# A change to a kernel

A Trainium2 kernel in raw Bass. Each change is traced through the code before it is run; then its result is given, and at the end why.

## The inputs

From the reference program:

~~~python
kernel_name = 'mk_perceiver_d1_seqx_r2_258c3a'
~~~

The reference program's inputs, by name, type and shape:

~~~text
x: float32 [16, 64, 512]
ctx_1024: float32 [16, 1601, 512]
mask_BxSxS2_ik1: int32 [16, 64, 1601]
L0_xattn_gamma: float32 [512]
L0_xattn_beta: float32 [512]
L0_attn_W_qkv: float32 [1536, 512]
L0_attn_W_out: float32 [512, 512]
L0_ffn_router_w: float32 [8, 512]
L0_ffn_expert_w1: float32 [8, 2048, 512]
L0_ffn_expert_w2: float32 [8, 512, 2048]
~~~

## The kernel

This version passes the check below. Parts that the changes do not touch are left out, as marked.

~~~python
from contextlib import ExitStack
import concourse.bass as bass
from concourse import mybir
ALU = mybir.AluOpType
ACT = mybir.ActivationFunctionType
AX = mybir.AxisListType
F32 = mybir.dt.float32
F32R = mybir.dt.float32r
I32 = mybir.dt.int32
P = 128
BATCH, SEQ, D = 16, 64, 512
T = 1601
TILES = BATCH * SEQ // P
KC = D // P
BLK = 512
CHUNKS = -(-T // P)
T_REST = T - (CHUNKS - 1) * P
NBLK = -(-T // BLK)
EXPERTS, FFN = 8, 2048
FB = FFN // BLK
FC = FFN // P
WB, WBLK = 2 * FB, KC * BLK
TOP_K = 2
TOKENS = TILES * P
SLOTS = (TOP_K * TOKENS + EXPERTS * (P - 1)) // P
ROOM = TOKENS // P + 1
PLACES = EXPERTS * ROOM
ROW = 16
WIDTHS = (288, 320, 288, 272, 256, 248, 240, 240)
MORE = 15
WIDEST = max(WIDTHS)
KINDS = WIDTHS + (P,)
LAG = 2
RING = 4
UP_BANKS = 3
TURN = 7
SCALE = float(D) ** -0.5
EPS = 1e-5
MASKED = -9000000000000000.0
LIMIT = 2.0 ** 53
HUGE = 3.0e38
GUESS = float(0x5F3759DF)
NEWTON = 3
C_ID, C_TRI, C_ONE, C_ME, C_SPARE, C_EXP = 0, P, 2 * P, 3 * P, 3 * P + 1, 3 * P + 2
C_ROOM = C_EXP + EXPERTS
C_SLOT = C_ROOM + EXPERTS
C_END = C_SLOT + SLOTS * EXPERTS
LOADED_TURNED = 3
PV_ORDER = [NBLK - 1] + list(range(NBLK - 1))
BANKS = 4
RESTS = 3
LAST = TILES - 1
def fill_order():
    for which in ("wq", "wk", "m"):
        for n in range(KC):
            yield which, 0, n
    for kind in ("xq", "rest0", "rest1", "qr"):
        yield kind, 0, 0
    for which in ("wv", "vo"):
        for n in range(KC):
            yield which, 0, n
    for kind in ("xq", "rest0", "rest1"):
        yield kind, 1, 0
    for r in range(1, TILES):
        for n in range(NBLK):
            yield "p", r - 1, n
        for kind, t in (("logit", r - 3), ("xn", r - 2), ("qr", r), ("rank", r - 3), ("g", r - 2), ("s", r - 2),
                        ("u", r - 2), ("pt", r - 2), ("out", r - 2), ("xq", r + 1), ("rest0", r + 1),
                        ("rest1", r + 1), ("xr", r - 2)):
            if 0 <= t < TILES:
                yield kind, t, 0
    for n in range(NBLK):
        yield "p", LAST, n
    for kind, t in (("logit", LAST - 2), ("xn", LAST - 1), ("rank", LAST - 2), ("g", LAST - 1), ("u", LAST - 1),
                    ("s", LAST - 1), ("xn", LAST), ("g", LAST), ("pt", LAST - 1), ("s", LAST), ("out", LAST - 1),
                    ("u", LAST), ("pt", LAST), ("xr", LAST - 1), ("out", LAST), ("logit", LAST - 1), ("xr", LAST),
                    ("logit", LAST), ("rank", LAST - 1), ("rank", LAST)):
        yield kind, t, 0
FILLS = list(fill_order())
FILL = {key: i for i, key in enumerate(FILLS)}
def by_act(kind, t, n):
    if kind == "xn":
        return t != LAST
    return n % 2 == 0 if kind in ("wq", "wk", "m") else kind not in ("out", "qr", "logit", "rank", "pt")
ACTS = [by_act(kind, t, n) for kind, t, n in FILLS]
def filled_at(kind, t, n=0):
    return FILL[kind, t, n] + 1
def copied_at(kind, t, n=0):
    i = FILL[kind, t, n]
    return ACTS[i], ACTS[:i + 1].count(ACTS[i])
def bank_at(kind, t, n=0):
    return NBLK + FILL[kind, t, n] % BANKS
def bank_before(kind, t, n=0):
    i = FILL[kind, t, n]
    return copied_at(*FILLS[i - BANKS]) if i >= BANKS else None
def scored_at(j, blk):
    return j * (NBLK - 1) + blk + 1
def summed_at(j, blk):
    return j * NBLK + PV_ORDER.index(blk) + 1
class Steps:
    def __init__(self, engine, semaphore):
        self.engine, self.semaphore, self.before, self.n = engine, semaphore, 0, 0
    def then_next(self, instruction):
        instruction.then_inc(self.semaphore, 1)
        self.n += 1
        self.engine.wait_ge(self.semaphore, self.before + self.n)
    def enter(self, turn, per_turn):
        self.start = self.before + self.n
        self.before, self.n, self.per_turn = turn * per_turn + self.start, 0, per_turn
    def leave(self, turns):
        assert self.n == self.per_turn, self.n
        self.before, self.n = self.start + turns * self.per_turn, 0
def tiles_in(width):
    return [(a, min(P, width - a)) for a in range(0, width, P)]
PER_CHUNK = [FC] * len(KINDS)
PER_BLOCK = [WB] * len(KINDS)
PER_TILE = [len(tiles_in(width)) for width in KINDS]
PER_THIRD = [[int(len(tiles_in(width)) > t) for width in KINDS] for t in range(3)]
PER_TURNED = [2 * int(width > 2 * P) for width in KINDS]
PER_TURNED_TILE = [len(tiles_in(width)) * int(width > 2 * P) for width in KINDS]
class Window:
    def __init__(self, kind, turn=None):
        self.kind, self.turn, self.width = kind, turn, KINDS[kind]
        self.tiles = tiles_in(self.width)
        self.turned = self.width > 2 * P
        self.par, self.ring = kind % 2, kind % 3
    def at(self, per_window, k=0):
        base = sum(per_window[:self.kind]) + k
        return base if self.turn is None else self.turn * per_window[self.kind] + base
STATIC = [Window(kind) for kind in range(EXPERTS)]
def block_due(w, c):
    if c % 2:
        return None
    if c < 8:
        return w, 4 + c // 2
    return (w + 1, c // 2 - 4) if w + 1 < EXPERTS else None
def yb_of(w, t):
    return (w.at(PER_TILE, t)) % 2 if w.turn is None else 0
def y_bank(w, t):
    return UP_BANKS + 2 * w.par + t
def y_free(w):
    same = [v for v in STATIC[:w.kind] if not v.turned and (w.turned or v.par == w.par)]
    return same[-1].at(PER_TILE, len(same[-1].tiles)) if same else 0
def build(nc, x, ctx_in, ctx_turned, mask, gamma, beta, w_qkv, w_out, w_router, w1, w2, consts, acc):
    tokens_x = nc.dram_tensor("tokens_x", (TOKENS + P, D), F32, kind="Internal").ap()
    slots_m = nc.dram_tensor("slots_m", (PLACES * P, ROW), F32, kind="Internal").ap()
    with ExitStack() as stack:
        def sb(name, shape, dt=F32):
            return stack.enter_context(nc.sbuf_tensor(name, shape, dt))
        def sem(name):
            return stack.enter_context(nc.semaphore(name))
        res = sb("res", [P, TILES * D])
        cst = sb("cst", [P, C_END])
        small = sb("small", [P, 64])
        route = sb("route", [P, 1400])
        zeros = sb("zeros", [P, D])
        row_no = sb("row_no", [P, PLACES], I32)[:]
        with nc.sbuf_tensor("arena", [P, 45704], F32) as arena:
            pass
        with (nc.sbuf_tensor("before_b", [P, 13312], F32), nc.sbuf_tensor("w_raw_b", [P, 2, WBLK], F32) as w_raw_b,
              nc.sbuf_tensor("before_a", [P, 8192], F32), nc.sbuf_tensor("w_raw_a", [P, 6, WBLK], F32) as w_raw_a):
            pass
        high_c = sb("high_c", [P, 2, WBLK], F32R)
        h_ring = sb("h_ring", [P, RING, 2, WIDEST], F32R)
        yT = sb("yT", [P, KC, WIDEST])
        sb("gap", [P, 256])
        high_a = sb("high_a", [P, 2, WBLK], F32R)
        yb_space = sb("yb_space", [P, 2 * D])
        low_b = sb("low_b", [P, 2, WBLK], F32R)
        high_b = sb("high_b", [P, 4, WBLK], F32R)
        low_a = sb("low_a", [P, 6, WBLK], F32R)
        rows_space = sb("rows_space", [P, 3, D])
        sb("rows_end", [P, 128])
        xT = sb("xT", [P, 2, 2, KC * WIDEST], F32R)
        hid = sb("hid", [P, 2, WIDEST])
        sb("arena_end", [P, 392])
        def view(at, *dims):
            n = 1
            for d in dims:
                n *= d
            a = arena[:, at:at + n]
            if len(dims) == 2:
                a = a.rearrange("p (a b) -> p a b", a=dims[0])
            if len(dims) == 3:
                a = a.rearrange("p (a b c) -> p a b c", a=dims[0], b=dims[1])
            return a
        ident = cst[:, C_ID:C_ID + P]
        before_me = cst[:, C_TRI:C_TRI + P]
        ones = cst[:, C_ONE:C_ONE + P]
        me = cst[:, C_ME:C_ME + 1]
        spare = cst[:, C_SPARE:C_SPARE + 1]
        expert_key = cst[:, C_EXP:C_EXP + EXPERTS]
        room_at = cst[:, C_ROOM:C_ROOM + EXPERTS]
        slot_no = cst[:, C_SLOT:C_END].rearrange("p (s e) -> p s e", e=EXPERTS)
        scores_w = view(0, KC, D)
        values_w = view(2048, KC, D)
        nobody = view(4096, PLACES, ROW)
        xn = arena[:, 4096:4608]
        xnT = view(4608, KC, P)
        gT = view(5120, KC, P)
        uu = arena[:, 5632:6144]
        xr = [arena[:, 6144 + i * D:6144 + (i + 1) * D] for i in range(2)]
        xrT = view(7168, KC, P)
        pr = arena[:, 7680:7680 + P]
        prT = arena[:, 7808:7808 + P]
        rw_sb = view(7936, KC, EXPERTS)
        mask_sb = arena[:, 8192:8192 + T].bitcast(I32)
        bound = arena[:, 9793:9793 + T]
        prob = arena[:, 11394:11394 + T]
        prob_by_row = prob[:, 0:T - T_REST].rearrange("q (b p c) -> q b c p", p=P, c=BLK // P)
        ctxb = [view(13312 + i * 4096, 2, 4, D) for i in range(NBLK - 1)]
        ctxT = [view(25600 + i * 4096, 2, KC, BLK) for i in range(NBLK - 1)]
        raw_q, raw_k = [view(17408 + i * WBLK, KC, D) for i in range(2)]
        turned_q, turned_k = [view(21504 + i * WBLK, KC, D) for i in range(2)]
        raw_v, raw_out, turned_v = raw_q, raw_k, turned_q
        probT = view(37888, CHUNKS, P)
        xqT = view(39552, KC, P)
        xq = arena[:, 40064:40064 + D]
        att = arena[:, 40576:40576 + D]
        gam = arena[:, 41088:41088 + D]
        bet = arena[:, 41600:41600 + D]
        ctxT_rest = view(42112, 2, KC, T_REST)
        rest = [view(42632 + i * 2 * D, 2, D) for i in range(RESTS)]
        yb = [yb_space[:, i * D:(i + 1) * D] for i in range(2)]
        xg = [rows_space[:, t, :] for t in range(3)]
        xT_parts = [[xT[:, par, part, :].rearrange("p (k t) -> p k t", k=KC) for part in range(2)] for par in range(2)]
        w_raw = [w_raw_a[:, j, :] for j in range(6)] + [w_raw_b[:, j, :] for j in range(2)]
        w_low = [low_a[:, j, :] for j in range(6)] + [low_b[:, j, :] for j in range(2)]
        w_high = ([high_a[:, j, :] for j in range(2)] + [high_b[:, j, :] for j in range(4)]
# ... lines 230 to 237 left out
        def rt(*dims):
            n = dims[0] * (dims[1] if len(dims) == 2 else 1)
            a = route[:, at[0]:at[0] + n]
            at[0] += n
            return a.rearrange("p (a b) -> p a b", a=dims[0]) if len(dims) == 2 else a
# ... lines 243 to 266 left out
        ps = stack.enter_context(nc.psum_tensor("ps", [P, 8 * BLK], F32))
        def bank(i, n=1):
            return ps[:, i * BLK:(i + n) * BLK]
# ... lines 270 to 284 left out
        pv_block = sem("pv_block")
# ... lines 286 to 305 left out
        w_high_ready, w_ready = sem("w_high_ready"), sem("w_ready")
# ... lines 307 to 314 left out
        def in_use(eng):
            return eng.value_load(used[0:1, :], min_val=0, max_val=MORE)
        def load_block(eng, e, j):
            w, n = (w2, j // 2) if j % 2 else (w1, j // 2)
            eng.dma_start(w_raw[j], w[bass.ds(e, 1), :, n * WBLK:(n + 1) * WBLK].rearrange("o p n -> p (o n)")
                          ).then_inc(raw_here[j], 16)
        def wait_past(eng, semaphore, value):
            if not isinstance(value, int) or value > 0:
                eng.wait_ge(semaphore, value)
        def tile_of(j):
            return res[:, j * D:(j + 1) * D]
        def runs(j):
            return 0 <= j < TILES
        def carry_waits(dve):
            dve.memset(small[:, 20:21], 0.0)
        def carry_pool_waits(pool, own, column=22):
            if not isinstance(own.before, int) or own.before + own.n >= 1:
                pool.wait_ge(own.semaphore, own.before + own.n)
            pool.tensor_tensor(small[:, column:column + 1], small[:, 21:22], small[:, 21:22], ALU.add
                               ).then_inc(own.semaphore, 1)
            own.n += 1
        def wait_copied(eng, kind, t, n=0):
            act, count = copied_at(kind, t, n)
            eng.wait_ge(copied[act], count)
        @block.sync
        def _(sp):
            def load_ctx(p, blk):
                if p >= 1:
                    sp.wait_ge(pv_block, summed_at(p - 1, blk))
                for b in range(2):
                    sp.dma_start(ctxb[blk][:, b, :, :],
                                 ctx_in[2 * p + b, blk * BLK:(blk + 1) * BLK, :].rearrange("(p c) d -> p c d", p=P)
                                 ).then_inc(ctx_here[blk], 16)
            def load_rest(p):
                if p >= RESTS:
                    sp.wait_ge(pv_block, summed_at(p - RESTS, NBLK - 1))
                for b in range(2):
                    sp.dma_start(rest[p % RESTS][0:T_REST, b, :], ctx_in[2 * p + b, (CHUNKS - 1) * P:T, :]
                                 ).then_inc(rest_here[p % RESTS], 16)
            def load_turned(p, blk):
                if p >= 1:
                    sp.wait_ge(scored, scored_at(p - 1, blk))
                for b in range(2):
                    sp.dma_start(ctxT[blk][:, b, :, :], ctx_turned[2 * p + b, :, LOADED_TURNED - 1 - blk, :, :]
                                 ).then_inc(ctxT_here[blk], 16)
            def load_mask(p):
                if p >= 1:
                    sp.wait_ge(bound_ready, p)
                sp.dma_start(mask_sb, mask[p * P:(p + 1) * P, :]).then_inc(mask_in, 16)
            def store_sum(t):
                act, count = copied_at("out", t)
                sp.wait_ge(copied[act], count)
                sp.dma_start(acc[t * P:(t + 1) * P, :], tile_of(t)).then_inc(acc_set, 16)
            def store_token(t):
                sp.wait_ge(xn2_ready, t + 1)
                sp.dma_start(tokens_x[t * P:(t + 1) * P, :], xr[t % 2]).then_inc(x_out[t % 2], 16)
# ... lines 371 to 445 left out
            def bounds(p):
                pool.wait_ge(mask_in, p * 16 + 16)
                if p >= 1:
                    wait_copied(pool, "qr", p - 1)
                carry_pool_waits(pool, own)
                pool.tensor_scalar(bound, mask_sb, 0, MASKED - LIMIT, ALU.is_equal, ALU.mult).then_inc(bound_ready, 1)
            def add_bias(j):
                pool.wait_ge(xq_ready, j + 1)
                carry_pool_waits(pool, own)
                pool.tensor_tensor(tile_of(j), tile_of(j), bet, ALU.add).then_inc(biased, 1)
            def places_kept(t):
                pool.wait_ge(sent, t * (16 * TOP_K))
                if t < TILES:
                    pool.tensor_tensor(small[:, 40 + t:41 + t], small[:, 21:22], small[:, 21:22], ALU.add
                                       ).then_inc(places_free, 1)
            def send(t):
                par = t % 2
                if t >= 1:
                    places_kept(t)
                pool.wait_ge(pos_ready, t + 1)
                carry_pool_waits(pool, own)
                for n in range(TOP_K):
                    where = bass.IndirectOffsetOnAxis(ap=pos[par][:, n:n + 1], axis=0)
                    pool.indirect_dma_start(out=slots_m, out_offset=where, in_=meta[par][:, n, :], in_offset=None
                                            ).then_inc(sent, 16)
# ... lines 471 to 489 left out
            def fetch(w, row):
                for t, (a, m) in enumerate(w.tiles):
                    pool.dma_start(ahead[w.ring][t][0:m, :], slots_m[bass.ds(row + a, m), :]).then_inc(m_here, 16)
                wait_past(pool, x_turned, w.at(PER_TILE))
                pool.wait_ge(m_here, w.at(PER_TILE, len(w.tiles)) * 16)
                for t, (a, m) in enumerate(w.tiles):
                    carry_pool_waits(pool, rows, 27)
                    pool.indirect_dma_start(
                        out=xg[t][0:m, :], out_offset=None, in_=tokens_x,
                        in_offset=bass.IndirectOffsetOnAxis(ap=ahead[w.ring][t].bitcast(I32)[0:m, 1:2], axis=0)
                    ).then_inc(x_here[t], 16)
            def add(w):
                for t, (a, m) in enumerate(w.tiles):
                    pool.wait_ge(y_ready, w.at(PER_TILE, t + 1))
                    carry_pool_waits(pool, own)
                    pool.indirect_dma_start(
                        out=acc, out_offset=bass.IndirectOffsetOnAxis(ap=ahead[w.ring][t].bitcast(I32)[0:m, 1:2], axis=0),
                        in_=yb[yb_of(w, t)][0:m, :], in_offset=None, compute_op=ALU.add).then_inc(added, 16)
                    pool.wait_ge(added, w.at(PER_TILE, t + 1) * 16)
# ... lines 509 to 534 left out
            def open_fill(kind, t, n=0):
                if (prev := bank_before(kind, t, n)) is not None:
                    act, count = prev
                    pe.wait_ge(copied[act], count)
                return bank(bank_at(kind, t, n))
            def turn_weights(kind, raw, hc):
                o = open_fill(kind, 0, hc)
                for k in range(KC):
                    mm = pe.transpose(o[:, k * P:(k + 1) * P], raw[:, k, hc * P:(hc + 1) * P], ident)
                mm.then_inc(filled, 1)
            def fold(kind, left, right):
                for m in range(KC):
                    o = open_fill(kind, 0, m)
                    for hc in range(KC):
                        mm = pe.matmul(o, left[:, hc, m * P:(m + 1) * P], right[:, hc, :],
                                       start=(hc == 0), stop=(hc == KC - 1))
                    mm.then_inc(filled, 1)
            def turn_rows(kind, t, rows):
                o = open_fill(kind, t)
                for k in range(KC):
                    mm = pe.transpose(o[:, k * P:(k + 1) * P], rows[:, k * P:(k + 1) * P], ident)
                mm.then_inc(filled, 1)
            def turn_query(p):
                pe.wait_ge(xq_ready, p + 1)
                turn_rows("xq", p, xq)
            def turn_rest(p):
                pe.wait_ge(rest_here[p % RESTS], p // RESTS * 32 + 32)
                for b in range(2):
                    o = open_fill(f"rest{b}", p)
                    for k in range(KC):
                        mm = pe.transpose(o[:, k * P:k * P + T_REST], rest[p % RESTS][0:T_REST, b, k * P:(k + 1) * P],
                                          ident[0:T_REST, 0:T_REST])
                    mm.then_inc(filled, 1)
            def scores(p, blk):
                if blk == 0:
                    wait_copied(pe, "xq", p)
                pe.wait_ge(ctxT_here[blk], p * 32 + 32)
                if p >= 1:
                    pe.wait_ge(masked, p * 2 if blk >= 2 else p * 2 - 1)
                for k in range(KC):
                    for b in range(2):
                        mm = pe.matmul(bank(blk)[64 * b:64 * b + 64, :], xqT[:, k, 64 * b:64 * b + 64],
                                       ctxT[blk][:, b, k, :], start=(k == 0), stop=(k == KC - 1))
                mm.then_inc(scored, 1)
            def rest_scores(p):
                wait_copied(pe, "rest1", p)
                o = open_fill("qr", p)
                for k in range(KC):
                    for b in range(2):
                        mm = pe.matmul(o[64 * b:64 * b + 64, 0:T_REST], xqT[:, k, 64 * b:64 * b + 64],
                                       ctxT_rest[:, b, k, :], start=(k == 0), stop=(k == KC - 1))
                mm.then_inc(filled, 1)
            def turn_prob(j):
                pe.wait_ge(exp_done, j + 1)
                for n, blk in enumerate(PV_ORDER):
                    o = open_fill("p", j, n)
                    for c in range(4 * blk, min(4 * blk + 4, CHUNKS)):
                        m = P if c < CHUNKS - 1 else T_REST
                        rows = prob_by_row[:, blk, c % 4, :] if blk < NBLK - 1 else prob[:, c * P:T]
                        mm = pe.transpose(o[0:m, (c % 4) * P:(c % 4 + 1) * P], rows, ident)
                    mm.then_inc(filled, 1)
# ... lines 596 to 613 left out
            def turn_first(t):
                pe.wait_ge(xn_ready, t + 1)
                turn_rows("xn", t, xn)
            def keys(t):
                wait_copied(pe, "xn", t)
                o = open_fill("g", t)
                for hc in range(KC):
                    for k in range(KC):
                        mm = pe.matmul(o[:, hc * P:(hc + 1) * P], scores_w[:, k, hc * P:(hc + 1) * P], xnT[:, k, :],
                                       start=(k == 0), stop=(k == KC - 1))
                mm.then_inc(filled, 1)
            def own_scores(t):
                wait_copied(pe, "g", t)
                o = open_fill("s", t)
                for k in range(KC):
                    mm = pe.matmul(o[:, 0:P], gT[:, k, :], xnT[:, k, :], start=(k == 0), stop=(k == KC - 1))
                mm.then_inc(filled, 1)
            def values(t):
                wait_copied(pe, "xn", t)
                o = open_fill("u", t)
                for k in range(KC):
                    mm = pe.matmul(o, xnT[:, k, :], values_w[:, k, :], start=(k == 0), stop=(k == KC - 1))
                mm.then_inc(filled, 1)
            def turn_own_probs(t):
                wait_copied(pe, "s", t)
                o = open_fill("pt", t)
                pe.transpose(o[:, 0:P], pr, ident).then_inc(filled, 1)
            def weigh(t):
                wait_copied(pe, "pt", t)
                wait_copied(pe, "u", t)
                o = open_fill("out", t)
                pe.matmul(o, prT, uu, start=True, stop=True).then_inc(filled, 1)
            def turn_second(t):
                pe.wait_ge(xn2_ready, t + 1)
                turn_rows("xr", t, xr[t % 2])
            def router(t):
                wait_copied(pe, "xr", t)
                if t == 0:
                    pe.wait_ge(rw_in, 16)
                o = open_fill("logit", t)
                for k in range(KC):
                    mm = pe.matmul(o[:, 0:EXPERTS], xrT[:, k, :], rw_sb[:, k, :], start=(k == 0), stop=(k == KC - 1))
                mm.then_inc(filled, 1)
            def ranks(t):
                par = t % 2
                pe.wait_ge(picked, t + 1)
                o = open_fill("rank", t)[:, 0:EXPERTS]
                pe.matmul(o, before_me, both[par], start=True, stop=False)
                pe.matmul(o, ones, cum[t], start=False, stop=True).then_inc(filled, 1)
# ... lines 663 to 746 left out
            def turn_x(w, t):
                a, m = w.tiles[t]
                pe.wait_ge(x_here[t], w.at(PER_THIRD[t], 1) * 16)
                wait_past(pe, x_ready, w.at(PER_TILE, t))
                for k in range(KC):
                    mm = pe.transpose(bank(TURN)[:, k * P:k * P + m], xg[t][0:m, k * P:(k + 1) * P], ident[0:m, 0:m])
                mm.then_inc(x_turned, 1)
            def turn_y(w, t):
                a, m = w.tiles[t]
                if t == 0:
                    pe.wait_ge(yT_by_act, w.at(PER_TURNED, 2))
                    pe.wait_ge(yT_by_dve, w.at(PER_TURNED, 2))
                else:
                    pe.wait_ge(y_ready, w.at(PER_TILE, t))
                for d in range(KC):
                    mm = pe.transpose(bank(TURN)[0:m, d * P:(d + 1) * P], yT[:, d, a:a + m], ident)
                mm.then_inc(y_turned, 1)
# ... lines 764 to 841 left out
            def copy_fill(kind, t, dst, n=0, shown=None):
                act.wait_ge(filled, filled_at(kind, t, n))
                o = bank(bank_at(kind, t, n))
                act.copy(dst, shown(o) if shown else o).then_inc(copied[True], 1)
            def by_chunk(o):
                return o.rearrange("p (k t) -> p k t", k=KC)
            def copy_query(p):
                act.wait_ge(filled, filled_at("xq", p))
                act.mul(xqT, by_chunk(bank(bank_at("xq", p))), SCALE).then_inc(copied[True], 1)
            def copy_rest(p):
                for b in range(2):
                    copy_fill(f"rest{b}", p, ctxT_rest[:, b, :, :], shown=lambda o: by_chunk(o)[:, :, 0:T_REST])
            def copy_probs(j):
                for n, blk in enumerate(PV_ORDER):
                    if blk < NBLK - 1:
                        copy_fill("p", j, probT[:, 4 * blk:4 * blk + 4, :], n, lambda o: o.rearrange("p (c q) -> p c q", c=4))
                    else:
                        copy_fill("p", j, probT[0:T_REST, CHUNKS - 1, :], n, lambda o: o[0:T_REST, 0:P])
            def exps(j):
                act.wait_ge(negtop_ready, j + 1)
                nc.scalar.activation(prob, prob, ACT.Exp, bias=negtop[:, j % 2:j % 2 + 1], scale=1.0,
                                     accum_out=rowsum[:, j % 2:j % 2 + 1]).then_inc(exp_done, 1)
            def own_exps(t):
                act.wait_ge(top_ready, t + 1)
                if t == 0:
                    act.wait_ge(pr_clear, 1)
                else:
                    act.wait_ge(filled, filled_at("pt", t - 1))
                o = bank(bank_at("s", t))
                for b in range(2):
                    q = slice(64 * b, 64 * b + 64)
                    e = nc.scalar.activation(pr[q, 64 * b:64 * b + 64], o[q, 64 * b:64 * b + 64], ACT.Exp,
                                             bias=own_negtop[q, :], scale=SCALE, accum_out=own_sum[q, :])
                e.then_inc(copied[True], 1)
            def gate_exp(t):
                act.wait_ge(picked, t + 1)
                nc.scalar.activation(ratio[t % 2], ratio[t % 2], ACT.Exp).then_inc(ratio_ready, 1)
            def split_high(w, j):
                act.wait_ge(raw_here[j], w.at([1] * len(KINDS), 1) * 16)
                act.copy(w_high[j], w_raw[j]).then_inc(w_high_ready, 1)
# ... lines 882 to 933 left out
            def gelu(w, c):
                act.wait_ge(up_done, w.at(PER_CHUNK, c + 1))
                wait_past(act, h_ready, w.at(PER_CHUNK, c - 1))
                nc.scalar.activation(hid[:, c % 2, 0:w.width], bank(c % UP_BANKS)[:, 0:w.width], ACT.Gelu).then_inc(gelu_done, 1)
            def high_h(w, c):
                act.wait_ge(gelu_done, w.at(PER_CHUNK, c + 1))
                wait_past(act, down_done, w.at(PER_CHUNK, c - RING + 1))
                act.copy(h_ring[:, c % RING, 0, 0:w.width], hid[:, c % 2, 0:w.width]).then_inc(h_high_ready, 1)
            def high_x(w, t):
                a, m = w.tiles[t]
                act.wait_ge(x_turned, w.at(PER_TILE, t + 1))
                act.copy(xT_parts[w.par][0][:, :, a:a + m], bank(TURN).rearrange("p (k t) -> p k t", k=KC)[:, :, 0:m]
                         ).then_inc(x_high_ready, 1)
            def keep_y(w):
                act.wait_ge(down_done, w.at(PER_CHUNK, FC))
                wait_past(act, y_turned, w.at(PER_TURNED_TILE))
                for d in range(2):
                    act.copy(yT[:, d, 0:w.width], bank(UP_BANKS + d)[:, 0:w.width]).then_inc(yT_by_act, 1)
# ... lines 952 to 978 left out
        def _(dve):
            own = Steps(dve, v_own)
            def rsqrt_start(v, variance):
                own.then_next(dve.tensor_scalar(v, variance, EPS, None, ALU.add))
                own.then_next(dve.tensor_scalar(rstd.bitcast(I32), v.bitcast(I32), -0.5, GUESS, ALU.mult, ALU.add))
                own.then_next(dve.tensor_scalar(v, v, -0.5, None, ALU.mult))
            def rsqrt_step(v):
                own.then_next(dve.scalar_tensor_tensor(out=half, in0=rstd, scalar=rstd, in1=v,
                                                       op0=ALU.mult, op1=ALU.mult))
                own.then_next(dve.scalar_tensor_tensor(out=rstd, in0=half, scalar=1.5, in1=rstd,
                                                       op0=ALU.add, op1=ALU.mult))
            def moments(src):
                carry_waits(dve)
                own.then_next(dve.bn_stats(stats, src))
                carry_waits(dve)
                own.then_next(dve.bn_aggr(mv, stats))
            def normalize(dst, src):
                moments(src)
                rsqrt_start(var, mv[:, 1:2])
                for _ in range(NEWTON):
                    rsqrt_step(var)
                return dve.tensor_scalar(dst, src, mv[:, 0:1], rstd, ALU.subtract, ALU.mult)
            def copy_fill(kind, n, dst):
                dve.wait_ge(filled, filled_at(kind, 0, n))
                dve.tensor_copy(dst, bank(bank_at(kind, 0, n))).then_inc(copied[False], 1)
            def queries(p):
                dve.wait_ge((x_in, x1_in, x_rest_in)[min(p, 2)], 16)
                if p >= 1:
                    dve.wait_ge(filled, filled_at("xq", p - 1))
                normalize(xq, tile_of(p)).then_inc(xq_ready, 1)
# ... lines 1009 to 1039 left out
            def first_norm(t):
                dve.wait_ge(res1, t + 1)
                if t == 0:
                    dve.wait_ge(zero_out, 32)
                if t >= 1:
                    dve.wait_ge(filled, filled_at("xn", t - 1))
                normalize(xn, tile_of(t)).then_inc(xn_ready, 1)
            def tops(t):
                dve.wait_ge(filled, filled_at("s", t))
                o = bank(bank_at("s", t))
                for b in range(2):
                    q = slice(64 * b, 64 * b + 64)
                    own.then_next(dve.tensor_reduce(own_top[q, :], o[q, 64 * b:64 * b + 64], AX.X, ALU.max))
                dve.tensor_scalar(own_negtop, own_top, -SCALE, None, ALU.mult).then_inc(top_ready, 1)
            def copy_pt(t):
                wait_copied(dve, "s", t)
                own.then_next(dve.reciprocal(own_inv, own_sum))
                dve.wait_ge(filled, filled_at("pt", t))
                dve.tensor_copy(prT, bank(bank_at("pt", t))[:, 0:P]).then_inc(copied[False], 1)
            def second_norm(t):
                dve.wait_ge(filled, filled_at("out", t))
                dve.scalar_tensor_tensor(out=tile_of(t), in0=bank(bank_at("out", t)), scalar=own_inv,
                                         in1=tile_of(t), op0=ALU.mult, op1=ALU.add).then_inc(copied[False], 1)
                wait_copied(dve, "out", t)
                if t >= 2:
                    dve.wait_ge(filled, filled_at("xr", t - 2))
                    dve.wait_ge(x_out[t % 2], t // 2 * 16)
                normalize(xr[t % 2], tile_of(t)).then_inc(xn2_ready, 1)
# ... lines 1068 to 1103 left out
            def split_low(w, j):
                dve.wait_ge(w_high_ready, w.at(PER_BLOCK, j + 1))
                dve.tensor_tensor(w_low[j], w_raw[j], w_high[j].bitcast(F32), ALU.subtract).then_inc(w_ready, 1)
# ... lines 1107 to 1120 left out
            for p in range(EXPERTS):
                own.then_next(dve.memset(capacity[:, p:p + 1], float(WIDTHS[p])))
            for kind, dst in (("wq", turned_q), ("wk", turned_k), ("m", scores_w)):
                for n in range(1, KC, 2):
# ... lines 1125 to 1204 left out
            def low_h(w, c):
                dve.wait_ge(h_high_ready, w.at(PER_CHUNK, c + 1))
                dve.tensor_tensor(h_ring[:, c % RING, 1, 0:w.width], hid[:, c % 2, 0:w.width],
                                  h_ring[:, c % RING, 0, 0:w.width].bitcast(F32), ALU.subtract).then_inc(h_ready, 1)
            def low_x(w, t):
                a, m = w.tiles[t]
                dve.wait_ge(x_high_ready, w.at(PER_TILE, t + 1))
                dve.tensor_tensor(xT_parts[w.par][1][:, :, a:a + m], bank(TURN).rearrange("p (k t) -> p k t", k=KC)[:, :, 0:m],
                                  xT_parts[w.par][0][:, :, a:a + m].bitcast(F32), ALU.subtract).then_inc(x_ready, 1)
            def keep_y(w):
                dve.wait_ge(down_done, w.at(PER_CHUNK, FC))
                wait_past(dve, y_turned, w.at(PER_TURNED_TILE))
                for d in range(2, KC):
                    dve.tensor_copy(yT[:, d, 0:w.width], bank(UP_BANKS + d)[:, 0:w.width]).then_inc(yT_by_dve, 1)
# ... lines 1219 to 1268 left out
def kernel(x, ctx_1024, mask_BxSxS2_ik1, L0_xattn_gamma, L0_xattn_beta, L0_attn_W_qkv, L0_attn_W_out,
# ... lines 1270 to 1300 left out
    args = [nc.dram_tensor(k, v.shape, mybir.dt.from_np(v.dtype), kind="ExternalInput").ap() for k, v in a.items()]
    out = nc.dram_tensor("out_0", (TOKENS + P, D), F32, kind="ExternalOutput").ap()
# ... lines 1303 to 1306 left out
~~~

## The check

Each version is built for the chip and then run in the instruction-level simulator with its race detector on. The run must end, and the outputs must be finite and agree with the reference within bounds. A version can fail by a data race, a semaphore race, a deadlock, NaN or inf, wrong values, a read of memory that it has not written, or a refusal by the build. The simulator fills memory that was never written with NaN and refuses most reads of bytes that still belong to an earlier tile. The race detector takes semaphore waits and drains, with what follows from them, as order. Queue order serves between TensorE's matmuls and transposes, except in the row-tile case below; on another engine it does not order a compute instruction's write after an earlier compute instruction's read, whatever the distance. It also counts as data races, when nothing orders them, two engines on one PSUM bank and 32-partition quadrant, reads included; two matmuls from different row tiles of one tiling mode into one bank and quadrant; and two Pool instructions in which different Q7 cores both read or both write the same 16 partitions, the cores being counted from each operand's start partition. A wait on an engine's compute instruction covers its earlier compute instructions. Most reads of SBUF or PSUM bytes last written under another tensor's name are refused, padding included.

## Change 1, to the kernel above

~~~diff
--- before.py
+++ after.py
@@ -26,7 +26,7 @@
 ROOM = TOKENS // P + 1
 PLACES = EXPERTS * ROOM
 ROW = 16
-WIDTHS = (288, 320, 288, 272, 256, 248, 240, 240)
+WIDTHS = (288, 256, 224, 320, 256, 128, 200, 240)
 MORE = 15
 WIDEST = max(WIDTHS)
 KINDS = WIDTHS + (P,)
~~~

### Trace

1. There is one hunk. `WIDTHS` becomes (288, 256, 224, 320, 256, 128, 200, 240). Derived values touched: `KINDS`, `tiles_in`, the `PER_*` lists other than `PER_CHUNK` and `PER_BLOCK`, `turned`, `y_free`, `yb_of`, the use of `y_bank` and the `capacity` memsets. These reach `xg`, `xT_parts`, `h_ring`, `yT`, `yb`, PSUM banks 3 to 7, and the counts of `x_here`, `m_here`, `x_turned`, `x_ready`, `y_turned`, `y_ready` and `added`.

2. Space and bounds. `WIDEST` stays 320, so `h_ring`, `yT`, `xT` and `hid` keep their sizes and no address moves. The widest turned output is 320 fp32 = 1280 bytes, inside a 2 KiB bank.

3. Tile tables. `PER_TILE` was [3,3,3,3,2,2,2,2,1] and is now [3,2,2,3,2,1,2,2,1]; the static sum goes from 20 to 17. `PER_THIRD[1]` is 1 for kinds 0 to 4, 6 and 7, else 0. `PER_THIRD[2]` is [1,0,0,1,0,...]. `PER_TURNED` is [2,0,0,2,0,...].

4. Are the gather counts still right when tile 2 skips two windows? `turn_x` waits `w.at(PER_THIRD[t], 1) * 16`. For w=0, t=2 this is 16; for w=3 it is 1+1=2, so 32. `fetch` increments `x_here[2]` once in each of those windows. For w=5 only `x_here[0]` is raised, to 96, and t=0 waits 6*16=96. At w=7, t=1 the value is 7*16=112, matching seven increments. `m_here` for w=5 waits 13 tiles, 208, and thirteen loads precede it. `xg[2]` reuse in w=3 waits `x_turned` at 7, covering window 0. These counts agree.

5. Turned windows are now 0 and 3 instead of 0 to 3, so a turned window follows straight ones. Does window 3 overwrite banks still being read? `y_bank` gives w=1 banks 5, 6 and w=2 banks 3, 4; window 3 fills banks 3 to 6. `y_free(w)` has `(w.turned or v.par == w.par)`, so w=3 selects [1, 2] and returns 3+2+2=7, the last tile of window 2. Since the count runs in window order, window 1 is covered. This clause gave 0 for every turned window before, and now does real work. Where the PE waits on it lies in left-out `down`.

6. Straight after turned: w=1 writes banks 5, 6 that `keep_y` of window 0 reads on DVE; w=4 writes banks 3, 4 read by ACT for window 3. `yT_by_act` and `yT_by_dve` reach 2 after window 0 and 4 after window 3, and `w.at(PER_TURNED)` gives 2 for w=1 and 4 for w=4. The wait itself is in left-out `down`, so nothing is charged. `turn_y` for w=3, t=0 waits `w.at(PER_TURNED, 2)` = 4 on both, correct. `keep_y` for w=3 waits `y_turned` at 3, exactly window 0's transposes.

7. Does the odd sum 17 harm `yb`? Tile indices alternate slots through index 16, which is slot 0; the first overflow window also uses slot 0, whereas before the last static tile used slot 1. `add` waits `added` after every scatter, so a full count exists to wait on. Overflow windows always share slot 0, so their writer needs that full count from turn to turn already. The writer's wait is in left-out `gate`; a one-tile-lag wait at the first overflow turn would not by itself cover the last static tile's scatter, but no printed line shows one.

8. Does overflow fit? Static capacity falls from 2152 to 1912 against 2048 routed entries, so at least 136 overflow. An expert gets at most 1024 tokens. Two full experts with widths 128 and 200 need 7+7=14 windows; experts of 128, 200 and 224 need at most floor((2048-552+381)/128)=14; all eight at most 9. `MORE` is 15. Per-expert rows end at most at 1024+127=1151, below `ROOM` times 128 = 1152. The `capacity` memsets follow `WIDTHS`; their use is left out.

9. New partial tiles are 96 and 72 rows. `turn_x` starts each at partition 0 with `ident[0:m, 0:m]`, and reading `xg[t][0:m, ...]` matches the gathered `[0:m, :]`. The Trainium skill's TensorE page ties the row tile to the operand's start partition, which stays 0. Operands stay fp32-aligned.

10. A one-tile static window appears at w=5. Loops in `fetch` and `add` enumerate `w.tiles`, and kind 8 already has one tile.

11. Weighing: every printed count follows `KINDS`. The riskiest new access is window 3's output into banks 3 to 6 after straight windows, closed by `y_free`'s `w.turned` clause as far as printed. Residual doubt sits with the slot-0 handover at the first overflow window, a possible race. A pass is forecast.

Verdict before the run: it passes the check (chance of passing: 68 in 100).

### Result

The version passed the check.

## Why change 1 passed

A near version failed with a data race:

~~~text
RaceCondition: Single-core race (core 0)
WRITE(high_b) without proper synchronization with prior op WRITE(w_raw_b) that updates raw_here7 to 16, but this WRITE only waited on raw_here7 >= 0. The prior op is SDMA packets on HWDGE queue of SP (qSPDynamicHW) engines 0,1,2,3,4,5,6,7,8,9,10,11,12,13,14,15 (#148 on engine 0).
Prior Instruction I-274 :  SP DMACopy wait:S[pv_block]>=30 out=[dt.float32@w_raw_b_set+2048:[[4096, 128], [1, 2048]]] in=[dt.float32@in_w2_set+6144:[[8192, 128], [1, 2048]]] queue=qSPDynamicHW mode=Copy oob_is_err=True cce_op=AluOpType.bypass single_packet=False ant_dge_precooked=True  update:S[raw_here7]+=16
[cut]
~~~

From that version to this one:

~~~diff
--- before.py
+++ after.py
@@ -27,5 +27,5 @@
 PLACES = EXPERTS * ROOM
 ROW = 16
-WIDTHS = (288, 256, 224, 272, 256, 128, 200, 240)
+WIDTHS = (288, 256, 224, 320, 256, 128, 200, 240)
 MORE = 15
 WIDEST = max(WIDTHS)
~~~

The easiest place to break was the hand-packed arena, through `WIDEST = max(WIDTHS)`. The new line moves 320 from the second window to the fourth, so `WIDEST` stays 320.

In floats, the tensors before `high_b` then are: `high_c` 4096, `h_ring` 2560, `yT` 1280, gap 256, `high_a` 4096, `yb_space` 1024, `low_b` 4096. So `low_b` spans 13312 to 17408, exactly `w_raw_b` behind `before_b` (13312), and `high_b` starts at 17408, just past it.

In the near version 272 stands for 320 and the maximum is 288. `h_ring` and `yT` together need 12 floats per unit of width, so `high_b` starts 384 floats earlier, at 17024, inside the second block of `w_raw_b`. The message shows exactly this: the DMA into `w_raw_b_set+2048` raises `raw_here7`, and the write to `high_b` waited on `raw_here7 >= 0` only. The writer is likely `split_high` for j=2, because `w_high[2]` is the first block of `high_b` and it waits on `raw_here[2]`.

The packing comes from the code. The rule that an unordered write is a race comes from the check and the message. The simulator's pass does not settle the chip.

The trace in hindsight. The forecast was right. Step 2 decided it: "`WIDEST` stays 320 ... no address moves". It did not say why this matters: it never set `high_b` beside `w_raw_b`, and step 11 named window 3's PSUM output as the riskiest access instead. The tile sums 20 and 17, the `x_here` values 32, 96 and 112, the `y_free` value 7 and the overflow bounds 14, 14 and 9 all recount. Steps 5, 6, 7 and 8 leaned partly on left-out lines. The pass shows that the waits behind the bank and slot-0 doubts raised no fault in this run; the 14-window overflow case was not shown to run.

To carry over. When a width table feeds a maximum that sizes tensors in a hand-packed overlay, recompute the maximum first, then add up the offsets to see that each tensor still lands on or beside the aliased buffer it was placed for.
